# Edge loop: where the engines wait for gathered rows and one-hots before the layer-one transposes and expansion

A Trainium2 kernel in raw Bass, reviewed for correctness before it was run.

## The reference

~~~python
import numpy as np
import jax
import jax.numpy as jnp
def _softmax(x, axis=-1):
    return jax.nn.softmax(x, axis=axis)
def _gelu(x):
    return jax.nn.gelu(x, approximate=True)
def _silu(x):
    return jax.nn.silu(x)
def _sigmoid(x):
    return jax.nn.sigmoid(x)
def _layernorm(x, axis=-1, eps=1e-05):
    m = jnp.mean(x, axis=axis, keepdims=True)
    v = jnp.var(x, axis=axis, keepdims=True)
    return (x - m) / jnp.sqrt(v + eps)
def _scatter_add(tgt, idx, src, axis=0):
    return tgt.at[idx].add(src)
def _segment_sum(src, seg, n):
    return jax.ops.segment_sum(src, seg, n)
kernel_name = 'mk_gnn_resnorm_d1_gnn_r8_42d599'
def setup_inputs(seed: int=0):
    np.random.seed(seed)
    _w = jnp.asarray
    def _rec_inputs():
        import jax
        import jax.numpy as jnp
        _gk = jax.random.key(seed)
        x = -0.000202 + 1 * jax.random.normal(jax.random.fold_in(_gk, 1), (6250, 128), jnp.float32)
        src = jax.random.randint(jax.random.fold_in(_gk, 2), (100000,), 0, 6250, jnp.int32)
        dst = jnp.minimum((6250 * jax.random.uniform(jax.random.fold_in(_gk, 3), (100000,)) ** 2.0).astype(jnp.int32), 49999)
        _o = jnp.argsort(dst, stable=True)
        src = src[_o]
        dst = dst[_o]
        return (x, src, dst)
    x, src, dst = _rec_inputs()
    def _L0_gnn_setup():
        import jax, jax.numpy as jnp
        import numpy as np
        N_NODES = 6250
        N_EDGES = 100000
        NODE_DIM = 128
        HIDDEN = 256
        def _glorot(key, shape):
            fan_in, fan_out = (shape[0], shape[1])
            lim = np.sqrt(6.0 / (fan_in + fan_out)).astype(np.float32)
            return jax.random.uniform(key, shape, jnp.float32, -lim, lim)
        key = jax.random.key(seed)
        ks = jax.random.split(key, 12)
        node_features = jax.random.normal(ks[0], (N_NODES, NODE_DIM), jnp.float32)
        edge_index = jax.random.randint(ks[1], (2, N_EDGES), 0, N_NODES, jnp.int64)
        return {'node_features': node_features, 'edge_index': edge_index, 'Wm1': _glorot(ks[2], (2 * NODE_DIM, HIDDEN)), 'bm1': jnp.zeros((HIDDEN,), jnp.float32), 'Wm2': _glorot(ks[3], (HIDDEN, HIDDEN)), 'bm2': jnp.zeros((HIDDEN,), jnp.float32), 'Wm3': _glorot(ks[4], (HIDDEN, NODE_DIM)), 'bm3': jnp.zeros((NODE_DIM,), jnp.float32), 'Wn1': _glorot(ks[5], (2 * NODE_DIM, HIDDEN)), 'bn1': jnp.zeros((HIDDEN,), jnp.float32), 'Wn2': _glorot(ks[6], (HIDDEN, NODE_DIM)), 'bn2': jnp.zeros((NODE_DIM,), jnp.float32)}
    _L0_gnn_all = _L0_gnn_setup()
    _L0_gnn_in = {k: v for k, v in _L0_gnn_all.items() if k in ('Wm1', 'bm1', 'Wm2', 'bm2', 'Wm3', 'bm3', 'Wn1', 'bn1', 'Wn2', 'bn2')}
    del _L0_gnn_all
    return {'x': x, 'src': src, 'dst': dst, 'L0_gnn_Wm1': _L0_gnn_in['Wm1'], 'L0_gnn_bm1': _L0_gnn_in['bm1'], 'L0_gnn_Wm2': _L0_gnn_in['Wm2'], 'L0_gnn_bm2': _L0_gnn_in['bm2'], 'L0_gnn_Wm3': _L0_gnn_in['Wm3'], 'L0_gnn_bm3': _L0_gnn_in['bm3'], 'L0_gnn_Wn1': _L0_gnn_in['Wn1'], 'L0_gnn_bn1': _L0_gnn_in['bn1'], 'L0_gnn_Wn2': _L0_gnn_in['Wn2'], 'L0_gnn_bn2': _L0_gnn_in['bn2']}
def reference(x, src, dst, L0_gnn_Wm1, L0_gnn_bm1, L0_gnn_Wm2, L0_gnn_bm2, L0_gnn_Wm3, L0_gnn_bm3, L0_gnn_Wn1, L0_gnn_bn1, L0_gnn_Wn2, L0_gnn_bn2):
    import jax
    import jax.numpy as jnp
    def _L0_gnn_ref(node_features, edge_index, Wm1, bm1, Wm2, bm2, Wm3, bm3, Wn1, bn1, Wn2, bn2):
        import jax, jax.numpy as jnp
        import numpy as np
        N_NODES = 6250
        N_EDGES = 100000
        NODE_DIM = 128
        HIDDEN = 256
        def _glorot(key, shape):
            fan_in, fan_out = (shape[0], shape[1])
            lim = np.sqrt(6.0 / (fan_in + fan_out)).astype(np.float32)
            return jax.random.uniform(key, shape, jnp.float32, -lim, lim)
        num_nodes = node_features.shape[0]
        row, col = (edge_index[0], edge_index[1])
        msg_in = jnp.concatenate([node_features[row], node_features[col]], axis=-1)
        h = jax.nn.relu(msg_in @ Wm1 + bm1)
        h = jax.nn.relu(h @ Wm2 + bm2)
        messages = h @ Wm3 + bm3
        agg = jax.ops.segment_sum(messages, col, num_segments=num_nodes)
        count = jax.ops.segment_sum(jnp.ones((messages.shape[0],), messages.dtype), col, num_segments=num_nodes)
        agg = agg / jnp.clip(count, 1.0)[:, None]
        node_in = jnp.concatenate([node_features, agg], axis=-1)
        upd = jax.nn.relu(node_in @ Wn1 + bn1) @ Wn2 + bn2
        return node_features + upd
    edge_index = jnp.stack([src, dst])
    x = _layernorm(x + _L0_gnn_ref(x, edge_index, L0_gnn_Wm1, L0_gnn_bm1, L0_gnn_Wm2, L0_gnn_bm2, L0_gnn_Wm3, L0_gnn_bm3, L0_gnn_Wn1, L0_gnn_bn1, L0_gnn_Wn2, L0_gnn_bn2), axis=-1)
    return x
_drawn_inputs = setup_inputs
def setup_inputs(seed=0):
    import zlib
    import numpy as np
    out = dict(_drawn_inputs(seed))
    spreads = {'L0_gnn_bm1': (0.0, 0.79),
     'L0_gnn_bm2': (0.0, 0.382),
     'L0_gnn_bm3': (0.0, 0.382),
     'L0_gnn_bn1': (0.0, 0.1),
     'L0_gnn_bn2': (0.0, 0.1)}
    factors = {}
    for name, (base, spread) in spreads.items():
        noise = np.random.default_rng([zlib.crc32(name.encode()), seed]).standard_normal(out[name].shape)
        drawn = base * np.exp(spread * noise) if base else spread * noise
        out[name] = jnp.asarray(drawn.astype(out[name].dtype))
    for name, factor in factors.items():
        out[name] = (out[name] * factor).astype(out[name].dtype)
    return out
~~~

## The kernel before

This version passed the check below.

Parts that the change does not touch are left out, as marked.

~~~python
from contextlib import ExitStack
import numpy as np
import concourse.bass as bass
from concourse import mybir
F32 = mybir.dt.float32
F32R = mybir.dt.float32r
I32 = mybir.dt.int32
I16 = mybir.dt.int16
ALU = mybir.AluOpType
ACT = mybir.ActivationFunctionType
AX = mybir.AxisListType
P = 128
TB = 2
EB = TB * P
U = 4
R = 4
RB = 4
RC = 2
AHEAD = 2
BACK = 5
LAG = AHEAD + 1
XB = 7
XA = 5
SPAN = 64
STRIDE = 96
QUARTER = 32
EPS = 1e-5
WHY = "worked out from nodes' numbers"
def gnn_layer(nc, x, src, dst, Wm1, bm1, Wm2, bm2, Wm3, bm3, Wn1, bn1, Wn2, bn2, out):
    N, D = x.shape
    (E,) = src.shape
    H = Wm1.shape[1]
    KH = H // P
    NW = -(-N // P)
    NLAST = N - (NW - 1) * P
    NBE = -(-E // EB)
    NB = -(-NBE // U) * U
    GR = 4
    BG = NB // GR
    NI = NB // U
    PAD_DST = NW * P - 1
    GW = 4
    NG = -(-NW // GW)
    HC = H + 2
    NFE = (NW * P - 1) // SPAN
    assert D == P and H == 2 * P and BG <= P and NI >= 5 and BACK == U + 1 and NW >= 4 and NW * P > N
    assert NW % GW == 1
    assert NG >= 11 and NW <= 64 and NFE < 128 and U == R and U % RB == 0 and U == 2 * RC
    a_table = nc.dram_tensor("a_table", [NW * P, H], F32, kind="Internal").ap()
    b_table = nc.dram_tensor("b_table", [(NW * P + SPAN) * 2, H], F32, kind="Internal").ap()
    rel_dram = nc.dram_tensor("rel_dram", [NB, EB], I16, kind="Internal").ap()
    mm_dram = nc.dram_tensor("mm_dram", [NB, 2], I32, kind="Internal").ap()
    with ExitStack() as ctx:
        def sb(name, shape, dt):
            return ctx.enter_context(nc.sbuf_tensor(name, shape, dt))
        def sem(name):
            return ctx.enter_context(nc.semaphore(name))
        f_x = sb("f_x", [P, NW, D], F32)
        agg = sb("agg", [P, (NW + 1) * HC], F32)
        iota16 = sb("iota16", [P, TB, P], I16)
        node_half_i = sb("node_half_i", [P, NFE + 1], I32)
        node_half = sb("node_half", [P, NFE + 1], F32)
        first_node = sb("first_node", [P, NW], F32)
        from_quarter = sb("from_quarter", [P, P // QUARTER], F32)
        to_quarter = sb("to_quarter", [P, P // QUARTER], F32)
        src_idx = sb("src_idx", [P, NB * TB], I32)
        dst_col = sb("dst_col", [P, NB * TB], F32)
        words_sp = sb("words_sp", [1, NB], I32)
        words_act = sb("words_act", [1, NB + 2 * U], I32)
# ... lines 70 to 72 left out
        w2 = sb("w2", [P, 2, KH, H], F32R)
        b2_bc = sb("b2_bc", [P, TB, H], F32)
        b3_rows = sb("b3_rows", [P, H], F32R)
        bn2_rows = sb("bn2_rows", [P, D], F32R)
# ... lines 77 to 80 left out
        ident = sb("ident", [P, P], F32)
        a_edge = sb("a_edge", [P, R * TB, H], F32)
        rel = sb("rel", [P, RC, 2 * EB], I16)
        b_win = sb("b_win", [P, RB, H], F32R)
        b_far = sb("b_far", [P, H], F32R)
        onehot_t = sb("onehot_t", [P, 3, EB], F32R)
        onehot = sb("onehot", [P, U + 1, TB, P], F32R)
        h1 = sb("h1", [P, U, 2, KH * EB], F32R)
        h2_hi = sb("h2_hi", [P, U, TB, HC], F32R)
        h2_lo = sb("h2_lo", [P, U, TB, H], F32R)
        FAR = 2
        FURTHER = U
        WORK = 11910
        work = sb("work", [P, WORK], F32)
        bank = [ctx.enter_context(nc.psum_tensor(f"bank{i}", [P, 512], F32)) for i in range(4)]
        sums = ctx.enter_context(nc.psum_tensor("sums", [P, 1024], F32))
        bank += [sums[:, 0:512], sums[:, 512:1024]]
        bank += [ctx.enter_context(nc.psum_tensor(f"bank{i}", [P, 512], F32)) for i in range(6, 8)]
        SUM = 4
# ... lines 100 to 109 left out
        class Carve:
            def __init__(self, region, limit):
                self.region, self.at, self.limit = region, 0, limit
            def __call__(self, *shape):
                cols = int(np.prod(shape))
                v = self.region[:, self.at:self.at + cols]
                self.at += cols
# ... lines 117 to 123 left out
                return v
        carve = Carve(a_edge[:, :, :].rearrange("p a h -> p (a h)"), R * TB * H)
        edges_in = carve(2 * GR * EB).bitcast(I32)
        carve = Carve(work, WORK)
# ... lines 128 to 172 left out
        F_ROW, F_UPD = 5, 4
        F_HID = ((2, 3), (6, 7))
# ... lines 175 to 226 left out
        s_zero = sem("s_agg_zeroed")
        s_g = [sem(f"s_gathered{k}") for k in range(R)]
        s_rc = [sem(f"s_rel_loaded{c}") for c in range(RC)]
        s_bw = [sem(f"s_b_win_loaded{c}") for c in range(RB)]
        s_bf = sem("s_b_far_loaded")
        s_ot = [sem(f"s_onehot_t_made{k}") for k in range(U)]
        s_otf = sem("s_far_onehot_t_made")
        s_ex = sem("s_expanded")
# ... lines 235 to 286 left out
        TWICE = (XA, XA + 3)
# ... lines 288 to 290 left out
        X_LAST = [NG - 1, NG - 2, NG - 3]
        assert x_groups(NG) == sorted(X_LAST) and all(g >= XB + x for x in range(NG - 3) for g in (XB + x,)
                                                      if x not in x_groups(g))
        X_ORDER = [k for k in range(NG - 3)] + X_LAST
        def x_banks(k):
# ... lines 296 to 298 left out
        BOTH = (NG - 4) // 3 * 3
# ... lines 300 to 324 left out
        def there(i, k):
            return not isinstance(i, int) or 0 <= U * i + k < NBE
        def among_last(i, k, n):
            return isinstance(i, int) and U * i + k >= NBE - n
        def nth_last(i, k, n):
            return U * i + k - (NBE - n) + 1
        def steps(i, back=BACK):
            return range(U + back) if isinstance(i, int) and i == NI - 1 else range(U)
        def words_of(i, back=BACK):
            return -(-len(steps(i, back)) // U) * U
        def nth(i, k, each=1):
            return i * each + k // U * each + each
        def load_words(e, words, first, n, top):
# ... lines 338 to 342 left out
        ACT_TOP = PAD_DST + 2**13 * NFE
        PE_TOP = NFE + 128 * (NW - 1) + 2**13
        DVE_TOP = 255 + 256 + 512 * NFE + 2**16 * (NW - 1) + 2**22
# ... lines 346 to 356 left out
        NPAIR = pair(NG - 1, (size(NG - 1) + 1) // 2 - 1)
        block = ctx.enter_context(nc.Block())
        @block.sync
        def _(sp):
# ... lines 361 to 387 left out
                             ).then_inc(s_bn1, 16)
            for g in range(5, NG):
                load_x(g)
            for t in range(TB):
                sp.dma_start(b2_bc[:, t, :], bm2.partition_broadcast(P)).then_inc(s_b2, 16)
            sp.dma_start(w3[:, :, :], Wm3.rearrange("(k p) d -> p k d", p=P)).then_inc(s_w3, 16)
            for k in range(2):
                sp.dma_start(b3_col[:, k:k + 1], bm3.rearrange("(p o) -> p o", o=1)).then_inc(s_w3, 16)
            sp.dma_start(wn2[:, :, :], Wn2.rearrange("(k p) d -> p k d", p=P)).then_inc(s_fw, 16)
            sp.wait_ge(s_const, 8)
            sp.dma_start(b_table[NW * P * 2:(NW * P + SPAN) * 2, :].rearrange("(p a) h -> p (a h)", a=2),
                         zeros[0:SPAN, :]).then_inc(s_bz, 16)
            def last_pair(g):
                return pair(g, (size(g) + 1) // 2 - 1)
            for g in range(1, NG + 1):
                k = g - 1
                sp.wait_ge(s_ac, last_pair(k))
                sp.dma_start(node_rows(a_table, k), a_out[:, k % 2, 0:size(k), :].rearrange("p n h -> p (n h)")
                             ).then_inc(s_as[k % 2], 16)
                for k in b_groups(g):
                    sp.wait_ge(s_bl, last_pair(k))
                    sp.dma_start(node_rows(b_table, k, 2),
                                 b_out[b_at(k)][:, 0:size(k), :, :].rearrange("p n a h -> p (n a h)").bitcast(F32)
                                 ).then_inc(s_bs[b_at(k)], 16)
                if g == 3:
                    sp.wait_ge(s_wi, 1)
                    for j in range(GR):
                        sp.dma_start(mm_dram[j * BG:(j + 1) * BG, :], minmax_i[0:BG, 2 * j:2 * j + 2]
                                     ).then_inc(s_scr, 16)
                if g == 4:
                    sp.wait_ge(s_scr, 16 * GR)
                    sp.dma_start(row_in[0:1, :], mm_dram.rearrange("(o b) c -> o (b c)", o=1)).then_inc(s_row, 16)
                if g == 5:
                    sp.wait_ge(s_rel16, 1)
                    for j in range(GR):
                        sp.dma_start(rel_dram[j * BG:(j + 1) * BG, :],
                                     rel16[0:BG, j * EB:(j + 1) * EB]).then_inc(s_scr_rel, 16)
            sp.wait_ge(s_scr_rel, 16 * GR)
            sp.wait_ge(s_bz, 16)
            for k in range(2):
                sp.wait_ge(s_as[k], 16 * ((NG + 1 - k) // 2))
            for k in range(3):
                sp.wait_ge(s_bs[k], 16 * b_uses(k, NG))
            sp.wait_ge(s_rw, 11)
            def body(i):
                first = load_words(sp, words_sp, i * U, U, PAD_DST)
                for k in range(U):
                    if there(i, k - RB):
                        sp.wait_ge(s_ex, i * U + (k - RB + (2 if k % 2 == 0 else 1)))
                    if k % 2 == 0:
                        sp.dma_start(rel[:, k // 2, :].rearrange("p (b e) -> p b e", b=2),
                                     rel_dram[bass.ds(i * U + k, 2), :].partition_broadcast(P)
                                     ).then_inc(s_rc[k // 2], 16)
                    if there(i, k):
                        if not isinstance(i, int) or i > 0:
                            sp.wait_ge(s_g[k % R], nth(i, k, 16 * TB))
                        sp.dma_start(b_win[:, k % RB, :].bitcast(F32),
                                     b_table[bass.ds(first[k] * 2, P), :]).then_inc(s_bw[k % RB], 16)
            bodies(sp, body)
            def load_x_again(g):
                if g < NG - 1:
                    sp.dma_start(x_res[:, g % 3, :, :].rearrange("p n d -> p (n d)"), node_rows(x, g)
                                 ).then_inc(s_xr[g % 3], 16)
                else:
                    sp.dma_start(x_res[0:NLAST, g % 3, 0, :], x[N - NLAST:N, :]).then_inc(s_xr[g % 3], 16)
            for g in range(3):
                load_x_again(g)
            for g in range(NG):
                if size(g + 3):
                    sp.wait_ge(s_fy, g + 1)
                    load_x_again(g + 3)
                sp.wait_ge(s_fo, g + 1)
                if g < NG - 1:
                    sp.dma_start(node_rows(out, g), f_out(g).rearrange("p n d -> p (n d)")).then_inc(s_fst[g % 2], 16)
                else:
                    sp.dma_start(out[N - NLAST:N, :], f_out(g)[0:NLAST, 0, :]).then_inc(s_fst[g % 2], 16)
            for k in range(2):
                sp.wait_ge(s_fst[k], 16 * ((NG + 1 - k) // 2))
        @block.gpsimd
        def _(pool):
            pool.memset(ident[:, :], 0.0).then_inc(s_zeros, 1)
            pool.wait_ge(s_zeros, 1)
            pool.affine_select(out=ident[:, :], in_=ident[:, :], compare_op=ALU.not_equal, fill=1.0,
                               base=0, pattern=[[-1, P]], channel_multiplier=1).then_inc(s_const, 1)
            pool.memset(edges_in[:, (GR - 1) * EB:GR * EB], PAD_DST).then_inc(s_pad, 1)
            pool.memset(edges_in[:, (2 * GR - 1) * EB:2 * GR * EB], 0).then_inc(s_pad, 1)
            pool.memset(f_x[:, NW - 1, :], 0.0).then_inc(s_xz, 1)
            pool.memset(ones2[:, :].bitcast(F32), 0.0).then_inc(s_zeros, 1)
            for rows in (b3_rows, bn2_rows):
                pool.memset(rows[:, :].bitcast(F32), 0.0).then_inc(s_zeros, 1)
            pool.wait_ge(s_zeros, 4)
            pool.memset(ones2[0:2, :].bitcast(F32), 1.0).then_inc(s_const, 1)
            pool.memset(h2_hi[:, :, :, H:HC].bitcast(F32), 1.0).then_inc(s_const, 1)
            pool.iota(node_half_i[:, :], pattern=[[P, NFE + 1]], base=0, channel_multiplier=1,
                      allow_small_or_imprecise_dtypes=True).then_inc(s_const, 1)
            pool.iota(first_node[:, :], pattern=[[P, NW]], base=0, channel_multiplier=0,
                      allow_small_or_imprecise_dtypes=True).then_inc(s_const, 1)
            pool.iota(iota16[:, :, :], pattern=[[0, TB], [1, P]], base=0, channel_multiplier=0,
                      allow_small_or_imprecise_dtypes=True).then_inc(s_const, 1)
            pool.memset(zeros[:, :], 0.0).then_inc(s_const, 1)
            pool.memset(from_quarter[:, :], 1.0).then_inc(s_mask, 1)
            pool.memset(to_quarter[:, :], 1.0).then_inc(s_mask, 1)
            pool.wait_ge(s_mask, 2)
            pool.affine_select(out=from_quarter[:, :], in_=from_quarter[:, :], compare_op=ALU.is_ge, fill=0.0,
                               base=0, pattern=[[-QUARTER, P // QUARTER]], channel_multiplier=1).then_inc(s_mask, 1)
            pool.affine_select(out=to_quarter[:, :], in_=to_quarter[:, :], compare_op=ALU.is_ge, fill=0.0,
                               base=-1, pattern=[[QUARTER, P // QUARTER]], channel_multiplier=-1).then_inc(s_mask, 1)
            pool.memset(words_act[0:1, :], 0).then_inc(s_wz, 1)
            pool.memset(words_pe[0:1, :], 0).then_inc(s_wz, 1)
            pool.memset(words_dve[0:1, :], 0).then_inc(s_wz, 1)
# ... lines 498 to 516 left out
            for b in range(NBE):
                if b >= R:
                    pool.wait_ge(s_ex, b - R + 1)
                for t in range(TB):
                    pool.indirect_dma_start(a_edge[:, b % R * TB + t, :], None, a_table,
                                            bass.IndirectOffsetOnAxis(ap=src_idx[:, b * TB + t:b * TB + t + 1],
                                                                      axis=0)
                                            ).then_inc(s_g[b % R], 16)
            pool.wait_ge(s_w2, LAG)
            for k in range(2):
                pool.memset(f_row[k].bitcast(F32), 0.0).then_inc(s_frz, 1)
        @block.scalar
        def _(act):
            act.wait_ge(s_w, 16)
            act.copy(wab[:, 0, :], w_stage[:, 0:2 * H]).then_inc(s_hi, 1)
            def edge_columns(n, col):
                for g in range(GR):
                    act.wait_ge(s_et, n * GR + g // 2 * 2 + 2)
                    act.copy(col[:, g * BG * TB:(g + 1) * BG * TB].rearrange("p (b t) -> p t b", t=TB),
                             bank[6 + g // 2][:, g % 2 * TB * BG:(g % 2 + 1) * TB * BG]
                             .rearrange("p (t b) -> p t b", t=TB)).then_inc(s_ec, 1)
            def b_hi(k):
                n = size(k)
                for q in range((n + 1) // 2):
                    m = min(n - 2 * q, 2)
                    act.wait_ge(s_pb, pair(k, q))
                    if q == 0 and b_uses(b_at(k), k):
                        act.wait_ge(s_bs[b_at(k)], 16 * b_uses(b_at(k), k))
                    if q == 0 and k == 2:
                        act.wait_ge(s_efs, 1)
                        act.wait_ge(s_efd, 1)
# ... lines 548 to 602 left out
            def body(i):
                if isinstance(i, int) and i == 0:
                    load_far(load_words(act, words_act, 0, 1, ACT_TOP)[0])
                far = load_words(act, flags_act, i, 1, NFE)[0]
                for k in steps(i):
                    if there(i, k):
                        if isinstance(i, int) and U * i + k < LAG:
                            put_b2(k)
                        act.wait_ge(s_ex, i * U + (k + 1))
                        act.activation(h1[:, k % U, 0, :], bank[k % 2][:, :], ACT.Relu).then_inc(s_h1h, 1)
                        if there(i, k - U):
                            act.wait_ge(s_h2l[k % U], nth(i, k - U))
                        if not isinstance(i, int) or U * i + k >= LAG:
                            put_b2(k)
                    if there(i, k - LAG):
                        if among_last(i, k - LAG, LAG):
                            act.wait_ge(s_w2, nth_last(i, k - LAG, LAG))
                        act.activation(h2_hi[:, (k - LAG) % U, :, 0:H],
                                       bank[H2[(k - LAG) % U]][:, :].rearrange("p (t h) -> p t h", t=TB),
                                       ACT.Relu).then_inc(s_h2h, 1)
                    if there(i, k) and there(i, k + 1):
                        with act.If(far > 0):
                            load_far(load_words(act, words_act, i * U + (k + 1), 1, ACT_TOP)[0])
# ... lines 626 to 633 left out
            for g in range(NG + 4):
# ... lines 635 to 654 left out
                n, k = size(g - 4), (g - 4) % 2
                if n and not by_dve(g - 4):
                    act.wait_ge(s_fnb, g - 3)
                    for w in range(n):
# ... lines 659 to 666 left out
        def _(dve):
# ... lines 668 to 798 left out
            for g in range(NG + 1):
# ... lines 800 to 821 left out
                                      ).then_inc(s_xl, 1)
                if g == 4:
                    dve.wait_ge(s_hi, 2)
                    dve.tensor_tensor(wna[:, 1, :], wn1[:, 0, :], wna[:, 0, :].bitcast(F32), ALU.subtract
                                      ).then_inc(s_wnas, 1)
                n, k = size(g - 1), g - 1
                for q in range((n + 1) // 2):
                    m = min(n - 2 * q, 2)
                    dve.wait_ge(s_pa, pair(k, q))
                    if k == 0 and q == 0:
                        dve.wait_ge(s_b1, 16)
                    if k >= 2 and q == 0:
                        dve.wait_ge(s_as[k % 2], k // 2 * 16)
                    dve.tensor_tensor(a_out[:, k % 2, 2 * q:2 * q + m, :],
                                      bank[2 + q][:, 0:m * H].rearrange("p (w h) -> p w h", h=H),
                                      b1_bc.unsqueeze(1).to_broadcast([P, m, H]), ALU.add
                                      ).then_inc(s_ac, 1)
                for k in b_groups(g):
                    n = size(k)
                    for q in range((n + 1) // 2):
                        m = min(n - 2 * q, 2)
                        dve.wait_ge(s_bh, pair(k, q))
                        rows = b_out[b_at(k)][:, 2 * q:2 * q + m, :, :]
                        dve.tensor_tensor(rows[:, :, 1, :],
                                          bank[4 + q][:, 0:m * H].rearrange("p (w h) -> p w h", h=H),
                                          rows[:, :, 0, :].bitcast(F32), ALU.subtract).then_inc(s_bl, 1)
            copy_w3_t()
            half_nodes()
            copy_wc()
            dve.wait_ge(s_ec, 2 * GR)
            dve.wait_ge(s_half, 2)
            dve.wait_ge(s_mask, 4)
            dve.wait_ge(s_zero, 1)
            dve.wait_ge(s_rw, 11)
            dve.wait_ge(s_bits, 1)
            dve.memset(bank[SUM][:, :], 0.0).then_inc(s_sz, 1)
            far_t = dve.alloc_register("far_spans_dve")
            own = dve.alloc_register("own_bank_dve")
            other = dve.alloc_register("other_bank_dve")
            swap = dve.alloc_register("swap_dve")
            more = dve.alloc_register("further_ranges_dve")
            added = dve.alloc_register("sums_added_dve")
            dve.reg_mov(far_t, 1)
            dve.reg_mov(more, 1)
            dve.reg_mov(own, 0)
            dve.reg_mov(other, 512)
            dve.reg_mov(added, 1)
            left = dve.alloc_register("range_left_dve")
            dve.reg_mov(left, 0)
            def make_onehot_t(i, k):
                at = k % 2 * EB
                if k % 2 == 0:
                    dve.wait_ge(s_rc[k // 2 % RC], nth(i, k, 16))
                dve.wait_ge(s_bw[k % RB], nth(i, k, 16))
                if isinstance(i, int) and U * i + k < U:
                    dve.wait_ge(s_g[k % R], nth(i, k, 16 * TB))
                dve.tensor_scalar(onehot_t[:, k % 2, :], rel[:, k // 2 % RC, at:at + EB],
                                  node_half[:, 0:1], None, ALU.is_equal).then_inc(s_ot[k % U], 1)
            def make_far_onehot_t(k, j):
                dve.wait_ge(s_exf, far_t)
                dve.reg_add(far_t, far_t, 1)
                at = k % 2 * EB
                dve.tensor_scalar(onehot_t[:, FAR, :], rel[:, k // 2 % RC, at:at + EB],
                                  node_half[:, bass.ds(j, 1)], None, ALU.is_equal).then_inc(s_otf, 1)
            def far_onehots_t(k, word):
                with dve.Fori(1, within((word >> 9) & 127, 1, NFE) + 1) as j:
                    make_far_onehot_t(k, j)
            def make_onehot(slot, i, k, w):
                return dve.scalar_tensor_tensor(
                    onehot[:, slot, :, :], iota16[:, :, :], first_node[:, bass.ds(w, 1)],
                    dst_col[:, bass.ds(i * (U * TB) + k * TB, TB)].unsqueeze(2).to_broadcast([P, TB, P]),
                    ALU.add, ALU.is_equal)
            def make_further_onehot(i, k, j):
                dve.wait_ge(s_sgm, more)
                dve.reg_add(more, more, 1)
                make_onehot(FURTHER, i, k, j).then_inc(s_ohm, 1)
            def bank_at(which):
                return sums[:, bass.ds(within(dve.snap(which), 0, 512), HC)]
            def half_of(which, start, j, half):
                quarter = within(start & 3, 0, 3)
                w = within((start >> 2) + j, 0, NW - 1)
                mask = (from_quarter, to_quarter)[half]
                return agg[:, bass.ds((w + half) * HC, HC)], bank_at(which), mask[:, bass.ds(quarter, 1)]
            def add_half(in_agg, at, mask):
                return dve.scalar_tensor_tensor(in_agg, at, mask, in_agg, ALU.mult, ALU.add)
            def end_range(i, k, word):
                start = word & 255
                dve.reg_mov(left, start)
                first = half_of(own, start, 0, 0)
                if among_last(i, k, BACK + 1):
                    dve.wait_ge(s_sg, nth_last(i, k, BACK + 1))
                dve.wait_ge(s_add, added)
                add_half(*first)
                further = (word >> 16) & 63
                with dve.If(further > 0):
                    add_half(*half_of(own, start, 0, 1)).then_inc(s_add, 1)
                    dve.reg_add(added, added, 1)
                    with dve.Fori(1, within(further, 1, NW - 1) + 1) as j:
                        make_further_onehot(i, k, j)
                        halves = [half_of(other, start, j, half) for half in range(2)]
                        dve.wait_ge(s_sgm, more)
                        dve.wait_ge(s_add, added)
                        add_half(*halves[0])
                        add_half(*halves[1]).then_inc(s_add, 1)
                        dve.reg_add(added, added, 1)
                dve.reg_mov(swap, own)
                dve.reg_mov(own, other)
                dve.reg_mov(other, swap)
            def end_second_half():
                add_half(*half_of(other, within(dve.snap(left), 0, 255), 0, 1)).then_inc(s_add, 1)
                dve.reg_add(added, added, 1)
            dve.nop().then_inc(s_add, 1)
            def body(i):
                words = load_words(dve, words_dve, i * U, words_of(i, BACK + 2), DVE_TOP)
                if isinstance(i, int) and i == 0:
                    make_onehot_t(0, 0)
                    make_onehot_t(0, 1)
# ... lines 939 to 942 left out
                for k in steps(i, BACK + 2):
# ... lines 944 to 951 left out
                    if there(i, k - LAG):
# ... lines 953 to 955 left out
                        dve.scalar_tensor_tensor(h2_lo[:, j, :, :],
                                                 bank[H2[j]][:, :].rearrange("p (t h) -> p t h", t=TB),
                                                 0.0, h2_hi[:, j, :, 0:H].bitcast(F32),
                                                 ALU.max, ALU.subtract).then_inc(s_h2l[j], 1)
                    with dve.If(word > 2**8 - 1):
# ... lines 961 to 963 left out
                        if there(i, k - BACK - 1):
                            with dve.If((word & 2**8) > 0):
                                end_range(i, k - BACK - 1, word)
                        if there(i, k) and there(i, k + 1):
                            with dve.If((word & (127 * 2**9)) > 0):
                                far_onehots_t(k + 1, word)
# ... lines 970 to 986 left out
            for g in range(NG + 4):
# ... lines 988 to 1013 left out
                if n:
                    for h in range(KH):
                        dve.wait_ge(s_fc, 2 * g + h + 1)
                        if g >= 2 and h == 0:
                            dve.wait_ge(s_fh, g - 1)
                        dve.tensor_tensor(f_feat_lo[:, k, h, 0:n * P], bank[h][:, 0:n * P],
# ... lines 1020 to 1034 left out
        def _(pe):
            pe.wait_ge(s_const, 1)
            def edge_transposes(n):
                for g in range(GR):
                    for t in range(TB):
                        rows = edges_f[0:BG, GR + g, :] if n == 0 else rel_win[0:BG, g, :]
                        at = (g % 2 * TB + t) * BG
                        ins = pe.transpose(bank[6 + g // 2][:, at:at + BG], rows[:, t * P:(t + 1) * P],
                                           ident[0:BG, 0:BG])
                    ins.then_inc(s_et, 1)
            def products(to, k, q, c):
                m = min(size(k) - 2 * q, 2)
                for w in range(m):
                    for n_, (xp, a) in enumerate(((0, 0), (0, 1), (1, 0))):
                        ins = pe.matmul(to[:, w * H:(w + 1) * H], x_part_of(k, xp, 2 * q + w),
                                        wab[:, a, c * H:(c + 1) * H], start=(w == 0 and n_ == 0), stop=(n_ == 2),
                                        skip_group_check=True)
                return ins
# ... lines 1053 to 1136 left out
            pe.reg_mov(more, 0)
            pe.reg_mov(own, 0)
            pe.reg_mov(other, 512)
            pe.reg_mov(both, 512)
            pe.reg_mov(ended, 1)
            pe.nop().then_inc(s_exf, 1)
            pe.nop().then_inc(s_sgm, 1)
            def expand(rows, hot, k):
                for h in range(KH):
                    ins = pe.matmul(bank[k % 2][:, h * EB:(h + 1) * EB], rows[:, h * P:(h + 1) * P], hot,
                                    start=False, stop=True, skip_group_check=True)
                return ins
            def expand_far(k):
                pe.reg_add(far_e, far_e, 1)
                pe.wait_ge(s_otf, far_e)
                pe.reg_add(far_b, far_b, 16)
                pe.wait_ge(s_bf, far_b)
                expand(b_far[:, :], onehot_t[:, FAR, :], k).then_inc(s_exf, 1)
            def bank_at(which):
                return sums[:, bass.ds(within(pe.snap(which), 0, 512), 512)]
            def first_sum(to, slot, k, start):
                return pe.matmul(to[:, 0:HC], onehot[:, slot, 0, :], h2_hi[:, k % U, 0, :], start=start,
                                 stop=False, skip_group_check=True)
            def other_sums(to, slot, k):
                pe.matmul(to[:, 0:H], onehot[:, slot, 0, :], h2_lo[:, k % U, 0, :], start=False, stop=False,
                          skip_group_check=True)
                pe.matmul(to[:, 0:HC], onehot[:, slot, 1, :], h2_hi[:, k % U, 1, :], start=False, stop=False,
                          skip_group_check=True)
                return pe.matmul(to[:, 0:H], onehot[:, slot, 1, :], h2_lo[:, k % U, 1, :], start=False, stop=True,
                                 skip_group_check=True)
            def sum_further(k):
                pe.reg_add(more, more, 1)
                pe.reg_add(ended, ended, 1)
                pe.wait_ge(s_ohm, more)
                first_sum(bank_at(other), FURTHER, k, True)
                other_sums(bank_at(other), FURTHER, k).then_inc(s_sgm, 1)
            def sum_all_further(k, word):
                further = (word >> 7) & 63
                with pe.If(further > 0):
                    with pe.Fori(1, within(further, 1, NW - 1) + 1):
                        sum_further(k)
                    pe.reg_add(settled, ended, 1)
                    pe.wait_ge(s_add, settled)
            def begin_range(k):
                pe.wait_ge(s_add, ended)
                pe.reg_add(ended, ended, 1)
                pe.reg_mov(own, other)
                pe.reg_sub(other, both, own)
                first_sum(bank_at(own), k % U, k, True)
            def body(i):
                words = load_words(pe, words_pe, i * U, words_of(i, BACK + 1), PE_TOP)
                for k in steps(i, BACK + 1):
                    word = words[k]
                    if there(i, k):
                        pe.wait_ge(s_ot[k % U], nth(i, k))
                        for t in range(TB):
                            for h in range(KH):
                                ins = pe.matmul(bank[k % 2][:, h * EB + t * P:h * EB + (t + 1) * P],
                                                a_edge[:, k % R * TB + t, h * P:(h + 1) * P], ident[:, :],
                                                start=(t == 0 and h == 0), stop=False, is_transpose=True,
                                                skip_group_check=True)
                        spans = word & 127
                        with pe.If(spans > 0):
                            with pe.Fori(1, within(spans, 1, NFE) + 1):
                                expand_far(k)
                        expand(b_win[:, k % RB, :], onehot_t[:, k % 2, :], k).then_inc(s_ex, 1)
                    if there(i, k - BACK):
                        if isinstance(i, int) and U * i + k == BACK:
                            pe.wait_ge(s_sz, 1)
                        pe.wait_ge(s_h2l[(k - BACK) % U], nth(i, k - BACK))
                        if there(i, k - BACK - 1):
                            with pe.If(word > 2**13 - 1):
                                sum_all_further(k - BACK - 1, word)
                                begin_range(k - BACK)
                            with pe.If(word < 2**13):
                                first_sum(bank_at(own), (k - BACK) % U, k - BACK, False)
                        else:
                            first_sum(bank_at(own), (k - BACK) % U, k - BACK, False)
                        ins = other_sums(bank_at(own), (k - BACK) % U, k - BACK)
                        if among_last(i, k - BACK, BACK + 1):
                            ins.then_inc(s_sg, 1)
                    elif there(i, k - BACK - 1):
                        sum_all_further(k - BACK - 1, word)
                    if there(i, k - AHEAD):
                        j = (k - AHEAD) % U
                        pe.wait_ge(s_h1l[j], nth(i, k - AHEAD))
                        for t in range(TB):
                            to = bank[H2[j]][:, t * H:(t + 1) * H]
                            for a, b in ((0, 0), (0, 1), (1, 0)):
                                for h in range(KH):
                                    ins = pe.matmul(to, h1[:, j, a, h * EB + t * P:h * EB + (t + 1) * P],
                                                    w2[:, b, h, :], start=False, stop=(a == 1 and h == KH - 1),
                                                    skip_group_check=True)
                        if among_last(i, k - AHEAD, LAG):
                            ins.then_inc(s_w2, 1)
            bodies(pe, body)
            pe.wait_ge(s_fw, 16)
            for g in range(NG + 2):
                n, k = size(g), g % 2
                if n:
                    if g >= 1:
                        pe.wait_ge(s_flo, 2 * g)
                        pe.wait_ge(s_fr, g)
                    for w in range(n):
                        pe.wait_ge(s_fm, g * GW + w + 1)
                        for h in range(KH):
                            pe.transpose(by_nodes(bank[h], g, w), f_mean[:, k, w, h * P:(h + 1) * P], ident[:, :])
                        ins = pe.transpose(by_nodes(bank[F_ROW][0:2, :], g, w), f_mean[:, k, w, H:HC], ident[:, :])
                    ins.then_inc(s_fmt, 1)
                j = 1 - k
                n = size(g - 1) * P
                if n:
                    pe.wait_ge(s_flo, 2 * g)
                    pe.wait_ge(s_fr, g)
                    pe.wait_ge(s_fse, 2 * g)
                    for h in range(KH):
# ... lines 1253 to 1255 left out
                        for c in range(KH):
                            for n_, (a, feat) in enumerate(((0, f_feat), (1, f_feat), (0, f_feat_lo))):
                                ins = pe.matmul(to, wc[:, a, c, h * P:(h + 1) * P], feat[:, j, c, 0:n], start=False,
                                                stop=(c == KH - 1 and n_ == 2), skip_group_check=True)
                    ins.then_inc(s_fh, 1)
                n = size(g - 2)
# ... lines 1262 to 1273 left out
_INS = ["x", "src", "dst"] + ["L0_gnn_" + n for n in
                              ("Wm1", "bm1", "Wm2", "bm2", "Wm3", "bm3", "Wn1", "bn1", "Wn2", "bn2")]
def kernel(**inputs):
# ... lines 1277 to 1281 left out
    for name in _INS:
        a = np.ascontiguousarray(inputs[name])
        arrays[f"in_{name}"] = a
        args.append(nc.dram_tensor(f"in_{name}", a.shape, mybir.dt.from_np(a.dtype), kind="ExternalInput").ap())
    shape = inputs["x"].shape
    args.append(nc.dram_tensor("out_0", shape, F32, kind="ExternalOutput").ap())
# ... lines 1288 to 1291 left out
~~~

## The change

The change lets TensorE transpose the gathered `a_edge` rows of a batch as soon as the gather has landed, without first waiting for that batch's one-hot. TensorE now waits on `s_g` itself, and its wait on `s_ot` moves down to just before the expansion matmuls that read `onehot_t`. SP and VectorE no longer wait on `s_g`, so `b_win` loads and one-hots are not held back by slow gathers.

~~~diff
--- before.py
+++ after.py
@@ -438,10 +438,8 @@
                         sp.dma_start(rel[:, k // 2, :].rearrange("p (b e) -> p b e", b=2),
                                      rel_dram[bass.ds(i * U + k, 2), :].partition_broadcast(P)
                                      ).then_inc(s_rc[k // 2], 16)
                     if there(i, k):
-                        if not isinstance(i, int) or i > 0:
-                            sp.wait_ge(s_g[k % R], nth(i, k, 16 * TB))
                         sp.dma_start(b_win[:, k % RB, :].bitcast(F32),
                                      b_table[bass.ds(first[k] * 2, P), :]).then_inc(s_bw[k % RB], 16)
             bodies(sp, body)
             def load_x_again(g):
@@ -872,10 +870,8 @@
                 at = k % 2 * EB
                 if k % 2 == 0:
                     dve.wait_ge(s_rc[k // 2 % RC], nth(i, k, 16))
                 dve.wait_ge(s_bw[k % RB], nth(i, k, 16))
-                if isinstance(i, int) and U * i + k < U:
-                    dve.wait_ge(s_g[k % R], nth(i, k, 16 * TB))
                 dve.tensor_scalar(onehot_t[:, k % 2, :], rel[:, k // 2 % RC, at:at + EB],
                                   node_half[:, 0:1], None, ALU.is_equal).then_inc(s_ot[k % U], 1)
             def make_far_onehot_t(k, j):
                 dve.wait_ge(s_exf, far_t)
@@ -1187,15 +1183,16 @@
                 words = load_words(pe, words_pe, i * U, words_of(i, BACK + 1), PE_TOP)
                 for k in steps(i, BACK + 1):
                     word = words[k]
                     if there(i, k):
-                        pe.wait_ge(s_ot[k % U], nth(i, k))
+                        pe.wait_ge(s_g[k % R], nth(i, k, 16 * TB))
                         for t in range(TB):
                             for h in range(KH):
                                 ins = pe.matmul(bank[k % 2][:, h * EB + t * P:h * EB + (t + 1) * P],
                                                 a_edge[:, k % R * TB + t, h * P:(h + 1) * P], ident[:, :],
                                                 start=(t == 0 and h == 0), stop=False, is_transpose=True,
                                                 skip_group_check=True)
+                        pe.wait_ge(s_ot[k % U], nth(i, k))
                         spans = word & 127
                         with pe.If(spans > 0):
                             with pe.Fori(1, within(spans, 1, NFE) + 1):
                                 expand_far(k)
~~~

## The check

The check is the build for the chip, then a run in the instruction-level simulator with its race detector on. The run must end, and the outputs must be finite and agree with the reference within bounds. The ways it can end:

A. it passes
B. a data race: two accesses to the same memory (SBUF, PSUM or DRAM) that nothing orders, a PSUM bank conflict among them
C. a semaphore race: a wait that different increments can meet, or an increment or clear that is not ordered with a wait and can change what the wait sees
D. deadlock or hang: instructions wait on each other for ever, whether the build finds the cycle, the simulator stops, or the run times out
E. NaN or inf turns up in an output or on the way
F. wrong values: finite, but they differ from the reference by more than the check allows
G. a read of memory that was never written or still holds another tile's data, or an access out of bounds
H. the build refuses the kernel: no space, an operand or instruction that the hardware rules do not allow, or a check of the builder such as low-precision accumulation
I. the chip stops the program with an error

## The review, before the run

**Gather to transposes (`a_edge`).** GpSimd writes slot `b % R` with two DMAs, each adding 16 to `s_g[b % R]`. PE waits for `nth(i, k, 16 * TB)`, that is 32 per use, so both DMAs have landed in full. The slot is refilled only after `pool.wait_ge(s_ex, b - R + 1)`, and `s_ex` follows the transposes on PE. RAW and WAR are both closed.

**`s_g` counts.** The increments for batch b+4 need batch b expanded, and that now follows PE's own wait on `s_g`. No wait can be met by a later batch's increments.

**`b_win` and `rel`.** SP still waits on `s_ex` for batch k-4, or through k-3 at even k, before it overwrites. VectorE still waits on `s_rc` and `s_bw`. The dropped `s_g` wait did not protect these buffers.

**`onehot_t`.** The `s_ot` wait still precedes `expand` and the far expansions.

**Deadlock.** The gather needs `s_ex` of batch k-4, and the one-hot needs earlier batches only. Moving the waits adds no cycle.

**PSUM `bank[k % 2]`.** This place deserves the least trust. `h * EB + t * P` with EB = 256 covers all 512 columns, so the transposes of batch k overwrite the whole bank. The bank last held batch k-2. Two engines read it:
- ScalarE: `act.activation(h1[:, k % U, 0, :], bank[k % 2][:, :], ACT.Relu)`.
- VectorE: the low part of `h1`, in lines not shown, signalled by `s_h1l`.

PE must know that both reads of batch k-2 are over before it transposes batch k. What PE has waited for by then:
- `s_h1l[j]` with `j = (k - AHEAD) % U` comes at the end of step k, after the transposes. The last such wait passed, in step k-1, covers batch k-3, which used the other bank.
- `s_ot` of batch k-1. VectorE prefills `make_onehot_t(0, 0)` and `make_onehot_t(0, 1)`, and `onehot_t` has two ordinary slots. So step m evidently makes batch m+2, after the low part of batch m. `s_ot` of k-1 therefore reaches only batch k-3.
- `s_g` of batch k. GpSimd had waited only for batch k-4 to be expanded, which says nothing about readers of the bank.
- - `s_h2l` of batch k-6, from step k-1, does not reach batch k-2 either.
- Waits on `s_add`, `s_otf` and `s_bf` are conditional and cannot guarantee it.

Before the change, `pe.wait_ge(s_ot[k % U], nth(i, k))` stood above the transposes. It meant that VectorE had made one-hot k, after its read of bank k % 2 for batch k-2. That read in turn follows ScalarE's. So `s_ot` doubled as the "bank is free" signal, and nothing visible replaces it.

First trips: step 0 fills `bank[0]`, `expand` raises `s_ex` to 1, and ScalarE begins reading `bank[0]`. Step 1 fills `bank[1]`. There is no second-layer work yet, since k - 2 < 0. At step 2 PE needs only `s_g[2] >= 32`, and the first four gathers need no `s_ex`. It can then write `bank[0]` while ScalarE or VectorE still reads batch 0. Even if timing kept them apart, no semaphore orders them. The Trainium skill's PSUM page requires a semaphore guard per bank and quadrant between engines, because the hardware does not arbitrate.

A second exposure is the first use. `s_ot[0]` also followed all of VectorE's setup, including `copy_w3_t()` and `copy_wc()`. `s_g[0]` does not show that those are over if they read banks 0 or 1.

The hidden VectorE lines could save this only if `make_onehot_t(k-1)` came after the low part of batch k-2. The two prefilled one-hots argue against it.

**Shapes, dtypes, numerics.** These are unchanged. The register form `nth(i, k, 16 * TB)` was already used on SP.

Chances: A 5%, B 87%, C 2%, D 2%, E 0.5%, F 2%, G 0.5%, H 0.5%, I 0.5%.

Forecast: B.

## The result

The version failed with a data race.

~~~text
PsumBankConflict: PSUM bank conflict (core 0): PE WRITE(bank0) and the earlier DVE READ(bank0) both use PSUM bank 0, partitions 0-31, and nothing orders them: the earlier instruction is DVE instruction #110 and engine PE is only synchronized with DVE instructions through #104. Two engines may not access one 2048-byte PSUM bank within the same 32-partition quadrant at the same time, reads included and whether or not their bytes overlap (here partitions 0-1 on DVE and 0-127 on PE): the bank is one single-ported RAM per partition and the hardware does not arbitrate. On trn2 the NEFF runs to completion and NRT reports TRAINIUM_NC_ERROR_TYPE_PSUM_COLLISION (NRT_EXEC_COMPLETED_WITH_ERR, code 1004), a colliding read can return corrupted data and a colliding Activation or DVE write is mostly dropped; measured for every pairing of a PE write, an Activation read or write and a DVE read or write in one block, clean across quadrants and across banks. Order the two with a semaphore wait, or put them on different banks. (neuron-cc's scheduler fences such pairs, in a pass concourse does not run; Tile serializes the accesses to each PSUM bank.)
Prior Instruction I-4449 : DVE TensorTensor wait:S[s_b3_parts]>=2 out=[dt.float32@work_set+11650:[[11910, 2], [1, 256]]] in=[dt.float32@bank0_set+256:[[512, 2], [1, 256]], dt.float32@work_set+11394:[[11910, 2], [1, 256]]] op=AluOpType.subtract  update:S[s_w3_wn1_copied]++1
Current Instruction I-8288 :  PE Matmult wait:S[s_gathered0]>=32 out=[dt.float32@bank0_set:[[512, 128], [1, 128]]] in=[dt.float32@ident_set:[[128, 128], [1, 128]], dt.float32@a_edge_set:[[2048, 128], [1, 128]]] start_tensor_calc=True stop_tensor_calc=False is_transpose=True tile_size=(128, 128) tile_position=(0, 0) 
~~~

## The repair

A later version passed the same check. Against the failing version:

~~~diff
--- before.py
+++ after.py
@@ -1179,25 +1179,30 @@
                 pe.reg_mov(own, other)
                 pe.reg_sub(other, both, own)
                 first_sum(bank_at(own), k % U, k, True)
             def body(i):
                 words = load_words(pe, words_pe, i * U, words_of(i, BACK + 1), PE_TOP)
                 for k in steps(i, BACK + 1):
                     word = words[k]
                     if there(i, k):
                         pe.wait_ge(s_g[k % R], nth(i, k, 16 * TB))
+                        if there(i, k - AHEAD):
+                            pe.wait_ge(s_h1l[(k - AHEAD) % U], nth(i, k - AHEAD))
+                        else:
+                            pe.wait_ge(s_ot[k % U], nth(i, k))
                         for t in range(TB):
                             for h in range(KH):
                                 ins = pe.matmul(bank[k % 2][:, h * EB + t * P:h * EB + (t + 1) * P],
                                                 a_edge[:, k % R * TB + t, h * P:(h + 1) * P], ident[:, :],
                                                 start=(t == 0 and h == 0), stop=False, is_transpose=True,
                                                 skip_group_check=True)
-                        pe.wait_ge(s_ot[k % U], nth(i, k))
+                        if there(i, k - AHEAD):
+                            pe.wait_ge(s_ot[k % U], nth(i, k))
                         spans = word & 127
                         with pe.If(spans > 0):
                             with pe.Fori(1, within(spans, 1, NFE) + 1):
                                 expand_far(k)
                         expand(b_win[:, k % RB, :], onehot_t[:, k % 2, :], k).then_inc(s_ex, 1)
                     if there(i, k - BACK):
                         if isinstance(i, int) and U * i + k == BACK:
                             pe.wait_ge(s_sz, 1)
                         pe.wait_ge(s_h2l[(k - BACK) % U], nth(i, k - BACK))
@@ -1210,19 +1215,20 @@
                         else:
                             first_sum(bank_at(own), (k - BACK) % U, k - BACK, False)
                         ins = other_sums(bank_at(own), (k - BACK) % U, k - BACK)
                         if among_last(i, k - BACK, BACK + 1):
                             ins.then_inc(s_sg, 1)
                     elif there(i, k - BACK - 1):
                         sum_all_further(k - BACK - 1, word)
                     if there(i, k - AHEAD):
                         j = (k - AHEAD) % U
-                        pe.wait_ge(s_h1l[j], nth(i, k - AHEAD))
+                        if not there(i, k):
+                            pe.wait_ge(s_h1l[j], nth(i, k - AHEAD))
                         for t in range(TB):
                             to = bank[H2[j]][:, t * H:(t + 1) * H]
                             for a, b in ((0, 0), (0, 1), (1, 0)):
                                 for h in range(KH):
                                     ins = pe.matmul(to, h1[:, j, a, h * EB + t * P:h * EB + (t + 1) * P],
                                                     w2[:, b, h, :], start=False, stop=(a == 1 and h == KH - 1),
                                                     skip_group_check=True)
                         if among_last(i, k - AHEAD, LAG):
                             ins.then_inc(s_w2, 1)
~~~

## Which parts matter

Each of these was run through the same check:

- only the part of the repair at lines 1188 to 1188 (from `for t in range(TB):`) of the failing version: passed the check
- only the part of the repair at lines 1194 to 1194 (from `pe.wait_ge(s_ot[k % U], nth(i, k))`) of the failing version: failed with a data race, as before
- only the part of the repair at lines 1219 to 1219 (from `pe.wait_ge(s_h1l[j], nth(i, k - AHEAD))`) of the failing version: failed with a data race, as before

## Why

**The fault.** The change put `pe.wait_ge(s_g[k % R], nth(i, k, 16 * TB))` where `pe.wait_ge(s_ot[k % U], nth(i, k))` had stood, and moved the `s_ot` wait below the transposes. `s_g` shows that the rows in `a_edge` have landed. It does not show that `bank[k % 2]`, which the transposes write, is free. The old `s_ot` wait had carried that as well, because VectorE raises it in program order after its earlier work.

**How the message comes about.** The PE instruction waits for `s_gathered0` >= 32 and is a transpose from `a_edge` offset 0 into `bank0` columns 0 to 127 with `start_tensor_calc=True`. `nth(i, k, 16 * TB)` is 32 only for i = 0 with k below `U`, and of those only k = 0 uses `s_g[0]`, so this is the first transpose of batch 0.

The other party is a VectorE subtract that waits on `s_b3_parts` and raises `s_w3_wn1_copied`. It reads `bank0` columns 256 to 511 on partitions 0 and 1. This is one-off set-up work: it precedes the edge loop on VectorE, while `make_onehot_t(0, 0)` is issued inside that loop. PE's waits order it behind VectorE only through #104, and the read is #110. In the passing version, `s_ot[0]` from `make_onehot_t(0, 0)` put PE behind #110. The columns are disjoint, but bank and quadrant are shared, and that is the conflict.

**The steady state.** The same lost order applies from batch 2 on. Batch k overwrites the bank from which ScalarE and VectorE took batch k-2. PE's wait on `s_h1l` for batch k-2 came after the transposes, at the end of the step. By the time of the transposes, PE had passed that wait only for batch k-3. The tool stopped at batch 0, so no run shows this second conflict by itself.

**What removes it.** The inserted lines before `for t in range(TB):` are the cure, and run alone they passed.
- For batches 0 and 1, `pe.wait_ge(s_ot[k % U], nth(i, k))` is again above the transposes. This branch answers the reported pair.
- For later batches, `pe.wait_ge(s_h1l[(k - AHEAD) % U], nth(i, k - AHEAD))` stands there instead. PE already reads both parts of `h1` on the strength of `s_h1l` alone, so that signal implies ScalarE's read is over as well as VectorE's.

This supplies real order between the engines and does not merely silence the check. It also keeps the aim of the change: from batch 2 on, the transposes need not wait for their own one-hot.

**What does not.** The other two parts drop waits that the first part makes redundant. Making the later `s_ot` wait conditional failed alone with a data race. Making the later `s_h1l` wait conditional also failed alone. The removed `s_g` waits on SP and VectorE stay removed in the passing version, so their removal is not the fault.

**Not settled.** A version with only the `else` branch was not run, so the runs do not separate the set-up conflict from the one at batch 2 and after. The source of the VectorE subtract, the wait that gave PE order through #104, and VectorE's read of batch k-2 from the bank are in lines left out.

## On a chip

Yes, if the two accesses overlap in time: the Trainium skill's PSUM page says that a TensorE write and a VectorE read on one bank and quadrant raise a collision error (status 1004), with no arbitration and mostly wrong data for the reader, even at disjoint columns. Nothing shown says whether the set-up read would still be running when the first gather lands. From batch 2 on, the overwrite could also destroy sums not yet read; that rests on the code alone.

## The review in hindsight

The forecast was right. The deciding step was to ask what else the moved wait had ordered: "So `s_ot` doubled as the "bank is free" signal, and nothing visible replaces it." Listing PE's remaining waits batch by batch supported that by elimination.

The reported pair was not the one the review ranked first. The review put its weight on batch k against batch k-2, and its walk through the first trips began "step 0 fills `bank[0]`", as if the bank were free then. The tool stopped exactly there, at batch 0. The review did name that exposure next, under "A second exposure is the first use", and rightly left it conditional because the bodies of the set-up functions are not printed. The steady-state conflict it ranked first was not shown separately by any run, though the passing repair guards that case too.

## What to carry to other kernels

When a wait is moved down or swapped for a narrower one, list everything the old wait ordered, and not only the buffer it is named after: a one-hot signal here also freed a PSUM bank. For each instruction now above the wait, check its output bank against the last reads and writes by every other engine, both in the steady loop and at the first trip, where set-up code may still be using it. Compare by bank and quadrant, since disjoint columns do not help.
